# A change to a kernel

A Trainium2 kernel in raw Bass. Each change is traced through the code before it is run; then its result is given, and at the end why.

## The inputs

From the reference program:

~~~python
kernel_name = 'mk_gnn_preln_d1_gnn_r64_4a9130'
~~~

The reference program's inputs, by name, type and shape:

~~~text
x: float32 [50000, 256]
src: int32 [12500]
dst: int32 [12500]
edge_type_2: int32 [12500]
edge_weight: float32 [12500]
L0_gnn_W_src: float32 [256, 256]
L0_gnn_W_dst: float32 [256, 256]
L0_gnn_att_src: float32 [2, 8, 32]
L0_gnn_att_dst: float32 [2, 8, 32]
L0_gnn_bias: float32 [256]
L0_gnn_ln1_g: float32 [256]
L0_gnn_ln1_b: float32 [256]
L0_gnn_ln2_g: float32 [256]
L0_gnn_ln2_b: float32 [256]
L0_gnn_ffn_W1: float32 [1024, 256]
L0_gnn_ffn_b1: float32 [1024]
L0_gnn_ffn_W2: float32 [256, 1024]
L0_gnn_ffn_b2: float32 [256]
~~~

## The kernel

This version passes the check below. Parts that the changes do not touch are left out, as marked.

~~~python
from contextlib import ExitStack
import numpy as np
import concourse.bass as bass
from concourse import mybir
F32 = mybir.dt.float32
F32R = mybir.dt.float32r
I32 = mybir.dt.int32
ALU = mybir.AluOpType
ACT = mybir.ActivationFunctionType
AX = mybir.AxisListType.X
P = 128
TG = 4
GR = TG * P
HEADS = 8
BLOCKS = P // HEADS
EPS = 1e-5
BIG = 1e30
NODES = 50000
class Step:
    def __init__(self, k, off, turn=2):
        self.k, self.off, self.turn = k, off, turn
    def __add__(self, d):
        return Step(self.k, self.off + d, self.turn)
    def __sub__(self, d):
        return Step(self.k, self.off - d, self.turn)
    @property
    def n(self):
        return self.turn * self.k + self.off
    def before(self, bufs):
        return (self.turn // bufs) * self.k + self.off // bufs
    @property
    def half(self):
        return self.before(2)
    @property
    def par(self):
        return self.off % 2
    def exists(self, count):
        return not isinstance(self.n, int) or 0 <= self.n < count
def chunks(j):
    return [Step(j.k, 2 * j.off + q, 2 * j.turn) for q in range(2)]
def wait_count(eng, sem, count):
    if not (isinstance(count, int) and count <= 0):
        eng.wait_ge(sem, count)
AB = 4
# ... lines 45 to 51 stand in the diff
RO = 4
ENDS_KEPT = 4
SPLITS = 9
NB = 4
TURN_AT = (1, 8)
RSTD_AT = (14, 26, 78)
STATS2_AT = 12
RELU2_AT = 26
def steps(eng, body, first, last, lo, hi, turn=2):
    for s in range(first, lo):
        body(Step(0, s, turn))
    if hi > lo:
        with eng.Fori(lo // turn, hi // turn) as k:
            for s in range(turn):
                body(Step(k, s, turn))
    for s in range(max(lo, hi), last):
        body(Step(0, s, turn))
def build(nc, x, ends_cols, next_cols, type_cols, weight_cols, dst_line, w_src_t, w_dst_t,
          att_src, att_dst, bias, g1, b1, g2, b2, g1_cols, b1_cols, w1_t, ffn_b1_cols, w2_t, ffn_b2, out):
    NROWS, D = x.shape
    NT = NODES // P + 1
    NG = (NT + TG - 1) // TG
    NR = NT * P
    NCH = next_cols.shape[1]
    EP = NCH * P
    BW = EP // BLOCKS
    NPAIR = NCH // 2
    C = D // HEADS
    KC = D // P
    F = w1_t.shape[1]
    MF = F // P
    SC = 2 * HEADS
    WV = D + 2 * SC
    EMPTY = EP
    SQ = 32
# ... lines 87 to 95 stand in the diff
    s_type = nc.dram_tensor("s_type", (EP, 1), I32, kind="Internal").ap()
    s_weight = nc.dram_tensor("s_weight", (EP, 1), I32, kind="Internal").ap()
    h_rows = [nc.dram_tensor(f"h_rows_{i}", (GR, D), F32, kind="Internal").ap() for i in range(2)]
    z_rows = [nc.dram_tensor(f"z_rows_{i}", (GR, D), F32, kind="Internal").ap() for i in range(2)]
    x_tiles = x[0:NR].rearrange("(p t) d -> p t d", p=P)
    out_tiles = out[0:NR].rearrange("(p t) d -> p t d", p=P)
    line_row = line.rearrange("e o -> o e")
    with ExitStack() as ctx:
        def sb(name, shape, dt=F32):
            return ctx.enter_context(nc.sbuf_tensor(name, shape, dt))
        def sem(name):
            return ctx.enter_context(nc.semaphore(name))
# ... lines 108 to 116 left out
        node_rows = sb("node_rows", [P, NT], I32)
# ... lines 118 to 135 left out
        arena = sb("arena", [P, ARENA])
        used = [0]
        def part(dims, dt=None):
            n = int(np.prod(dims))
            a = arena[:, used[0]:used[0] + n]
            used[0] += n
            assert used[0] <= ARENA
            if dt is not None:
                a = a.bitcast(dt)
            if len(dims) == 2:
                a = a.rearrange("p (a b) -> p a b", a=dims[0])
            if len(dims) == 3:
                a = a.rearrange("p (a b c) -> p a b c", a=dims[0], b=dims[1])
            return a
        edge_ends = part([NCH, 2], I32)
        src_i, dst_i = edge_ends[:, :, 0], edge_ends[:, :, 1]
        next_i, type_i = part([NCH], I32), part([NCH], I32)
        ew, type_1, type_0, last = (part([NCH]) for _ in range(4))
        dst_f = part([NCH + 1])
# ... lines 155 to 161 stand in the diff
        chunk_base, place_trash = part([1]), part([1])
        chunk_i, fix_pos = part([2], I32), part([1], I32)
        line_ch = part([P + 2], I32)
        line_f = part([P + 2])
        bounds = part([3, NCH])
        firsts, lasts, befores = (bounds[:, n, :] for n in range(3))
        up, down = part([NCH]), part([NCH])
        starts_here, whole, fin_keep, gin_keep = (part([NCH]) for _ in range(4))
        fin_new, gin_new, fin, gin = (part([NCH]) for _ in range(4))
        in_first, in_last, not_first, not_last = (part([P]) for _ in range(4))
        reset_f, reset_b, keep_f, keep_b = (part([P]) for _ in range(4))
        first_n, goes_on, spans, fixed = (part([1]) for _ in range(4))
        edge_max, edge_sum = part([2, HEADS]), part([2, HEADS])
        minus_dst = part([NCH])
        edges_end = used[0]
        src_sc, dst_sc = part([NCH, SC]), part([NCH, 2 * SC])
        msg_out = part([MB, 2, D])
        base = part([4, D])
        msg_late = arena[:, edges_end:edges_end + (SB - SBN) * 2 * D].rearrange("p (a b) -> p a b", b=D)
        assert edges_end + (SB - SBN) * 2 * D <= used[0]
        both = part([2 * NCH, HEADS])
        alpha, own = both[:, 0:NCH, :], both[:, NCH:2 * NCH, :]
        soft = part([NCH, HEADS])
        records_at = used[0]
        cand, scan_a, scan_b = (part([HEADS, P]) for _ in range(3))
        prob = part([2 * HEADS, P])
        rec_out = arena[:, records_at:records_at + 2 * RO * D].rearrange("p (a b) -> p a b", a=2 * RO)
# ... lines 189 to 195 stand in the diff
        used[0] = edges_end
        w_src, w_dst = part([KC, D]), part([KC, D])
        att = part([4, D])
        att_prod = part([D])
        proj_f = part([KC, 2 * SC])
        used[0] = edges_end
        all_dst, all_num = part([EP], I32), part([BW], I32)
        w1, w2, w_lift = part([KC, F]), part([MF, D]), part([KC, D])
        cmp_a = xb[:, 0, :, :].rearrange("p t d -> p (t d)")[:, 0:BW]
        cmp_b = xb[:, 1, :, :].rearrange("p t d -> p (t d)")[:, 0:BW]
        counts = h[:, 0, 0, 0:2 * BLOCKS]
        number_f = h[:, 0, 1, 0:NCH]
        rank_f = h[:, 0, 2, 0:NCH]
# ... lines 209 to 214 stand in the diff
        y, z = part([TG, D]), part([TG, D])
        res = part([2, TG, D])
        u = part([TG, D])
        ob = part([2, TG, D])
        y_stat, y_mv = part([TG, 6]), part([TG, 2])
# ... lines 220 to 222 left out
        hq, zq = part([NQ, KC * SQ]), part([NQ, KC * SQ])
        h_t, z_t = part([KC, GR]), part([KC, GR])
        def pb(name):
            return ctx.enter_context(nc.psum_tensor(name, [P, 2, 512], F32))
        ps_t, ps_x, ps_f, ps_a = pb("ps_t"), pb("ps_x"), pb("ps_f"), pb("ps_a")
        (weights_in, rows_in, cols_in, consts, setup_step, hidden_in, hidden_pe, hidden_made, proj_hi_ready, weights_split, line_in,
         flag_sum, flag_pe, flag_done, all_in, num_ready, rank_step, ranked, moved_copied, sorted_out, sorted_in, in_order,
# ... lines 230 to 236 stand in the diff
         x_res_ready, res_part, res_ready, f_done, act_hi_ready, act_f_ready, act_lo_ready, act_used,
         h_stored, z_stored, h_quarters, z_quarters, h_turned, z_turned,
         u_ready, u_stats, u_prepared, u_scaled, out_step, out_ready) = (sem(n) for n in """
         weights_in rows_in cols_in consts setup_step hidden_in hidden_pe hidden_made proj_hi_ready weights_split line_in
         flag_sum flag_pe flag_done all_in num_ready rank_step ranked moved_copied sorted_out sorted_in in_order
# ... lines 242 to 248 stand in the diff
         x_res_ready res_part res_ready f_done act_hi_ready act_f_ready act_lo_ready act_used
         h_stored z_stored h_quarters z_quarters h_turned z_turned
         u_ready u_stats u_prepared u_scaled out_step out_ready""".split())
        def sem_pair(name):
            return [sem(f"{name}_{i}") for i in range(2)]
        rec_in, stored = (sem_pair(n) for n in ("rec_in", "stored"))
# ... lines 255 to 261 stand in the diff
            b = f.off % XB
            return xb[:, b, :, :] if b < XK else xb_early[:, b - XK, :, :]
        def wide(a, dims):
            return a.to_broadcast(dims)
        def records_stored(eng):
            for i in range(RO):
                eng.wait_ge(agg_stored[i], 16 * ((NPAIR + RO - 1 - i) // RO))
        def loaded(j):
            b = j.off % SB
            return msg_soon[:, 2 * b:2 * b + 2, :] if b < SBN else msg_late[:, 2 * (b - SBN):2 * (b - SBN) + 2, :]
        def load_ends(eng, c):
            to = 2 * (NPAIR - ENDS_KEPT)
            eng.dma_start(fix_ends[c:to:2, :, :], sums[0:EP].rearrange("(j p c) d -> c j p d", p=P, c=2)[c][0:NPAIR - ENDS_KEPT, 0:P:P - 1, :]).then_inc(fix_in, 16)
        def by_quarter(a):
            return a.rearrange("p (q b f) -> p q b f", q=QS, b=KC)
        def by_half(a):
            return a.rearrange("p (b q f) -> p q b f", q=QS, b=KC)
        def acc(i):
            return ps_a if i.par == 0 else ps_t
        def tiles(g):
            return min(TG, NT - TG * g.n)
        def node_buf(g):
            return (g.off + NPAIR) % NB
        def front_stats(eng, f):
# ... lines 286 to 290 left out
            for t in range(TG):
                eng.bn_aggr(mv[:, f.off % 4, t, :], stat[:, t, :]).then_inc(x_stats, 1)
# ... lines 293 to 315 left out
        def front_relu(eng, f):
            eng.wait_ge(x_scaled, f.n // 2 + 1)
            wait_count(eng, xt_turned, KC * (f.n - 1))
            for t in range(TG):
                eng.activation(h[:, f.par, t, :], gather_buf(f)[:, t, :], ACT.Relu,
                               bias=shift[:, f.off % 4, t:t + 1], scale=rstd[:, f.off % 4, t:t + 1]).then_inc(h_ready, 1)
# ... lines 322 to 334 left out
        def front_lo(eng, f):
            wait_count(eng, xs_done, TG * (f.n - 1))
            for k in range(KC):
                eng.wait_ge(xt_hi, KC * f.n + k + 1)
                eng.tensor_tensor(zt[1][:, f.par, k, :], ps_t[:, k, :], zt[0][:, f.par, k, :].bitcast(F32),
                                  ALU.subtract).then_inc(xt_lo, 1)
        def front_project(eng, f, t, c1):
            if t == 0:
                eng.wait_ge(xt_lo, KC * f.n + KC)
            if t < 2:
                wait_count(eng, xs_out, 2 * (f.n - 1) + 1)
                to = ps_x[:, t, 0:c1]
            else:
                wait_count(eng, msg_made, 2 * (f.n - 2) + t - 1)
                wait_count(eng, xs_out, 2 * (f.n - 1))
                to = (ps_f if f.par == 0 else ps_a)[:, t - 2, 0:c1]
            n = 0
            for k in range(KC):
                for a, b in ((0, 0), (0, 1), (1, 0)):
                    ins = eng.matmul(to, zt[a][:, f.par, k, t * P:(t + 1) * P],
# ... lines 355 to 362 left out
        def _(sp):
# ... lines 364 to 368 left out
            def quarter(q):
                return slice(SQ * q, SQ * q + SQ)
            def rows_of(a, q):
                return a.rearrange("(q b f) n -> q f b n", q=QS, b=KC)[q]
            def cols_of(a, q):
                return a.rearrange("o (q b f) -> q f (b o)", q=QS, b=KC)[q]
            for q in range(QS):
# ... lines 376 to 379 left out
            for q in range(QS):
                sp.dma_start(w_lift[quarter(q)], rows_of(w_src_t, q)).then_inc(rows_in, 16)
                sp.dma_start(g1_col[quarter(q)], cols_of(g1, q), allow_slow_non_contiguous=True).then_inc(rows_in, 16)
            for n, a in enumerate((bias, g1, b1, g2, b2, ffn_b2)):
                sp.dma_start(rows[:, n, :], a.to_broadcast([P, D])).then_inc(rows_in, 16)
            sp.wait_ge(line_in, 16)
            sp.wait_ge(in_order, 1)
            sp.dma_start(line_ch[0:NCH, :], bass.AP(line.tensor, 0, [[P, NCH], [1, P + 2]])).then_inc(line_ch_in, 16)
# ... lines 388 to 395 stand in the diff
                    sp.wait_ge(h_ready, TG * (NPAIR - NB + g.n + 1))
                wait_count(sp, nh_ready, TG * (g.n - NB + 1))
                sp.sem_inc(sp_gate, 1)
                wait_count(sp, x_res_ready, g.n - NB + 1)
                sp.dma_start(xb[:, b, 0:tiles(g), :], x_tiles[:, bass.ds(TG * g.n, tiles(g)), :]).then_inc(x_in[b], 16)
            def pair(j):
# ... lines 402 to 404 left out
                sp.dma_start(msgs.rearrange("(j p c) d -> j p c d", p=P, c=2)[j.n],
                             msg_out[:, j.off % MB, :, :]).then_inc(msg_stored[j.off % MB], 16)
# ... lines 407 to 409 left out
            steps(sp, pair, 0, NPAIR, *PAIR_LOOP)
            def load_pair(j):
                if not j.exists(NPAIR):
                    return
                b = j.off % SB
# ... lines 415 to 420 left out
                wait_count(sp, agg_done, j.n + 1 - SB)
                sp.dma_start(loaded(j), msgs.rearrange("(j p c) d -> j p c d", p=P, c=2)[j.n]).then_inc(msg_loaded[b // 2], 16)
            def sum_pair(j):
# ... lines 424 to 426 left out
                b = 2 * (j.off % RO)
# ... lines 428 to 432 left out
                sp.wait_ge(rec_made, j.n + 1)
                if j.n >= NPAIR - ENDS_KEPT:
                    for c in range(2):
                        sp.dma_start(fix_ends[2 * j.n + c:2 * j.n + c + 1, :, :], rec_out[0:P:P - 1, b + c, :]).then_inc(fix_in, 16)
                sp.dma_start(sums[0:EP].rearrange("(j p c) d -> j p c d", p=P, c=2)[j.n],
                             rec_out[:, b:b + 2, :]).then_inc(agg_stored[j.off % RO], 16)
            steps(sp, sum_pair, 1 - SB, NPAIR, *SUM_LOOP)
            def quarters(n, tile, rows_n, stored_n, landed, turned, to):
# ... lines 441 to 444 left out
                for q in range(QS):
                    sp.dma_start(to[SQ * q:SQ * q + SQ, :, :], rows_n[n % 2].rearrange("(j n) (q e) -> q n j e", n=SQ, q=QS)[q]).then_inc(landed, 16)
            def nodes(i):
# ... lines 448 to 456 left out
                if o.exists(NG):
                    sp.wait_ge(out_ready, o.n + 1)
                    sp.dma_start(out_tiles[:, bass.ds(TG * o.n, tiles(o)), :], ob[:, o.par, 0:tiles(o), :]).then_inc(stored[o.par], 16)
            steps(sp, nodes, -1, NG + 1, *NODE_LOOP)
# ... lines 461 to 464 left out
        def _(pool):
            pool.memset(ident[:, :], 0.0).then_inc(consts, 1)
            pool.memset(ones[:, :], 1.0).then_inc(consts, 1)
            pool.memset(eps[:, :], EPS).then_inc(consts, 1)
            pool.memset(minus_half[:, :], -0.5).then_inc(consts, 1)
            pool.memset(node_rows[:, :], EMPTY).then_inc(empty_set, 1)
            pool.iota(target_i, pattern=[[P, NCH]], base=0, channel_multiplier=1).then_inc(consts, 1)
            pool.iota(place_i.rearrange("p (j c) -> p j c", c=2), pattern=[[2 * P, NPAIR], [1, 2]], base=0, channel_multiplier=2).then_inc(consts, 1)
            pool.iota(chunk_i[:, 0:1], pattern=[[1, 1]], base=0, channel_multiplier=1).then_inc(consts, 1)
# ... lines 474 to 480 stand in the diff
                               pattern=[[1, NCH]], channel_multiplier=-1).then_inc(consts, 1)
            pool.affine_select(out=lower, in_=bounds[:, 1, :], compare_op=ALU.is_gt, fill=0.0, base=0,
                               pattern=[[-1, NCH]], channel_multiplier=1).then_inc(consts, 1)
            pool.wait_ge(flag_done, 1)
            pool.wait_ge(line_in, 16)
            pool.wait_ge(cols_in, 16 * 4)
            disorder = pool.value_load(flag_i[0:1, 0:1], min_val=0, max_val=EP)
            with pool.If(disorder > 0):
                pool.wait_ge(weights_split, 2 * KC)
                pool.dma_start(all_dst, line_row[0:1, 1:EP + 1].to_broadcast([P, EP])).then_inc(all_in, 16)
                pool.iota(all_num, pattern=[[1, BW]], base=0, channel_multiplier=0).then_inc(num_ready, 1)
# ... lines 492 to 494 left out
                with pool.Fori(0, NCH) as c:
                    for n, a in enumerate((rank_i, rank1_i, src_i, dst_i, type_i, ew.bitcast(I32))):
                        pool.tensor_copy(moved[:, n:n + 1], a[:, bass.ds(c, 1)]).then_inc(moved_copied, 1)
                    pool.wait_ge(moved_copied, 6 * c + 6)
                    pool.sem_inc(pool_gate, 1)
                    for to, at, n in ((s_src, 0, 2), (line, 1, 3), (s_type, 0, 4), (s_weight, 0, 5)):
                        pool.indirect_dma_start(to, bass.IndirectOffsetOnAxis(ap=moved[:, at:at + 1], axis=0),
# ... lines 502 to 504 left out
                for to, of in ((src_i, s_src), (dst_i, line[1:EP + 1]), (next_i, line[2:EP + 2]), (type_i, s_type),
                               (ew.bitcast(I32), s_weight)):
                    pool.dma_start(to, of.rearrange("(c p) o -> p (c o)", p=P), allow_slow_non_contiguous=True).then_inc(sorted_in, 16)
                pool.wait_ge(sorted_in, 16 * 5)
            pool.memset(flag_f, 0.0).then_inc(in_order, 1)
            def gather(j):
                if not j.exists(NPAIR):
                    return
                b = j.off % XB
                for t in range(TG):
                    wait_count(pool, h_ready, TG * (j.n - XB) + t + 1)
                    at = edge_ends[:, 2 * j.n + t % 2, 1 - t // 2:2 - t // 2]
                    pool.indirect_dma_start(gather_buf(j)[:, t, :], None, x,
                                            bass.IndirectOffsetOnAxis(ap=at, axis=0)).then_inc(gathered[b], 16)
# ... lines 519 to 528 stand in the diff
                wait_count(pool, nh_ready, TG * (g.n - 1))
                pool.tensor_tensor(n_rstd[:, g.par, :], n_var[:, g.par, :], minus_half[:, 0:TG], ALU.pow).then_inc(n_pow, 1)
                pool.wait_ge(n_pow, g.n + 1)
                pool.tensor_tensor(n_shift[:, g.par, :], n_mm[:, g.par, :], n_rstd[:, g.par, :], ALU.mult).then_inc(n_scaled, 1)
            def pair(j):
                gather(j)
# ... lines 535 to 547 stand in the diff
                pool.sem_inc(pool_gate, 1)
                for t in range(tiles(g)):
                    at = node_rows[:, TG * g.n + t:TG * g.n + t + 1]
                    pool.indirect_dma_start(rec[:, g.par, t, :], None, sums,
                                            bass.IndirectOffsetOnAxis(ap=at, axis=0)).then_inc(rec_in[g.par], 16)
            def first_rstd(n):
# ... lines 554 to 561 left out
            def input_residual(n):
                b = node_buf(n)
                pool.wait_ge(x_in[b], 16 * (n.before(NB) + 1))
                wait_count(pool, out_ready, n.n - NB + 1)
                pool.tensor_tensor(x_res[:, n.off % NB], xb[:, b, :, :], wide(rows[:, 4:5, :], [P, TG, D]), ALU.add).then_inc(x_res_ready, 1)
            def first_residual(n):
                pool.wait_ge(z_ready, n.n + 1)
                wait_count(pool, u_ready, 2 * (n.n - 1))
                if n.n == 0:
                    for t in range(TG):
                        ins = pool.tensor_tensor(by_quarter(res[:, n.par, t, :]), by_half(z[:, t, :]), by_quarter(rows[:, 1, :]), ALU.mult)
# ... lines 573 to 577 left out
            def input_lo(a):
                pool.wait_ge(nt_hi, KC * a.n + KC)
                pool.tensor_tensor(xt[1][:, :, :], h_t, xt[0][:, :, :].bitcast(F32), ALU.subtract).then_inc(nt_lo, KC)
            def z_rest(n):
                pool.wait_ge(zt_hi, KC * n.n + KC)
                pool.tensor_tensor(zt[1][:, n.par, :, :], z_t, zt[0][:, n.par, :, :].bitcast(F32), ALU.subtract).then_inc(zt_lo, KC)
# ... lines 584 to 604 left out
                if n.n > 1 and n.exists(NG):
                    z_rest(n)
            input_residual(Step(0, 0, 4))
            pool.wait_ge(fix_made, 1)
            records_stored(pool)
            pool.wait_ge(empty_stored, 16)
# ... lines 611 to 617 stand in the diff
            steps(pool, nodes, -1, NG + 1, *NODE_LOOP)
        @block.scalar
        def _(act):
            act.dma_start(w_src, w_src_t.rearrange("(k p) n -> p k n", p=P)).then_inc(weights_in, 16)
# ... lines 622 to 628 stand in the diff
            for k in range(KC):
                act.wait_ge(setup_step, 8 * k + 8)
                act.copy(proj[0][:, k, D:WV], proj_f[:, k, :]).then_inc(proj_hi_ready, 1)
            def ffn_hi():
                act.wait_ge(setup_step, 16 + KC + 1 + D // SQ)
                for k in range(KC):
# ... lines 635 to 638 left out
            def pair(j):
# ... lines 640 to 646 left out
                if j.exists(NPAIR):
                    act.wait_ge(xs_done, TG * j.n + 2)
                    wait_count(act, msg_made, 2 * (j.n - 1))
                    act.copy(base[:, 2 * j.par:2 * j.par + 2, :], ps_x[:, :, 0:D])
# ... lines 651 to 655 left out
            steps(act, pair, -4, NPAIR, *PAIR_LOOP)
            def input_relu(a):
# ... lines 658 to 660 left out
                for t in range(TG):
                    to, of = h[:, a.par, t, :], xb[:, node_buf(a), t, :]
                    act.activation(by_half(to) if a.n < 2 else to, by_quarter(of) if a.n < 2 else of, ACT.Relu,
# ... lines 664 to 669 left out
            act.activation(prob[0:NCH], prob[0:NCH], ACT.Exp).then_inc(exp_ready, 1)
            act.activation(unread[:, :], ones[:, :], ACT.Gelu)
            def equals(j):
                act.wait_ge(line_turned, j.n + 1)
                wait_count(act, agg_done, j.n - 1)
                two = slice(2 * j.par, 2 * j.par + 2)
                for q in range(2):
                    act.activation(distance[:, 2 * j.par + q, :], ps_f[:, j.par, q * P:(q + 1) * P], ACT.Abs,
                                   bias=minus_dst[:, 2 * j.n + q:2 * j.n + q + 1], scale=1.0).then_inc(distance_made, 1)
                act.wait_ge(distance_made, 2 * j.n + 2)
                act.activation(eq[:, two, :], distance[:, two, :], ACT.Relu, bias=ones[:, :], scale=-1.0).then_inc(eq_ready, 1)
# ... lines 681 to 695 left out
            def first_norm(n):
# ... lines 697 to 700 left out
                for t in range(TG):
                    to, of = z[:, t, :], y[:, t, :]
                    ins = act.activation(by_half(to) if n.n == 0 else to, by_quarter(of) if n.n == 0 else of, ACT.Identity, bias=y_shift[:, t:t + 1],
# ... lines 704 to 732 left out
            def sum_pair(j):
# ... lines 734 to 736 left out
                if j.n == RELU2_AT:
                    input_relu(Step(0, 2, 4))
            act.wait_ge(masks_made, 1)
            steps(act, sum_pair, 0, NPAIR, *SUM_LOOP)
            steps(act, nodes, -1, NG, *NODE_LOOP)
        @block.vector
        def _(dve):
            def link(ins, s, n):
# ... lines 745 to 752 stand in the diff
            dve.tensor_copy(flag_i[0:1, :], ps_a[0:1, 0, 0:1]).then_inc(flag_done, 1)
            dve.wait_ge(weights_in, 16 * 6)
            n = 0
            for k in range(KC):
                for v in range(4):
                    w = w_src if v < 2 else w_dst
                    link(dve.tensor_tensor(att_prod, w[:, k, :], att[:, v, :], ALU.mult), setup_step, n + 1)
                    link(dve.tensor_reduce(proj_f[:, k, v * HEADS:(v + 1) * HEADS], att_prod.rearrange("p (h c) -> p h c", h=HEADS),
                                           AX, ALU.add), setup_step, n + 2)
                    n += 2
            for c0, c1, of in ((0, D, w_src), (D, WV, proj_f)):
                for k in range(KC):
                    dve.wait_ge(proj_hi_ready, k + 1 if c0 == 0 else KC + k + 1)
                    dve.tensor_tensor(proj[1][:, k, c0:c1], of[:, k, :], proj[0][:, k, c0:c1].bitcast(F32), ALU.subtract).then_inc(weights_split, 1)
            def ffn_scale():
                dve.wait_ge(rows_in, 16 * (7 + 2 * QS))
# ... lines 769 to 771 left out
                for q in range(QS):
                    for k in range(KC):
                        p, c = slice(SQ * q, SQ * q + SQ), SQ * (KC * q + k)
                        dve.tensor_tensor(w_lift[p, k, c:c + SQ], w_lift[p, k, c:c + SQ], ident[p, p], ALU.add).then_inc(setup_step, 1)
            def ffn_lo():
                dve.wait_ge(proj_hi_ready, 4 * KC + 1)
                for k in range(KC):
                    dve.tensor_tensor(lift[1][:, k, :], w_lift[:, k, :], lift[0][:, k, :].bitcast(F32), ALU.subtract).then_inc(weights_split, 1)
                for k in range(KC):
                    dve.tensor_tensor(ffn1[1][:, k, :], w1[:, k, :], ffn1[0][:, k, :].bitcast(F32), ALU.subtract).then_inc(weights_split, 1)
                dve.tensor_tensor(ffn2[1][:, :, :], w2, ffn2[0][:, :, :].bitcast(F32), ALU.subtract).then_inc(weights_split, 1)
            link(dve.tensor_copy(dst_f[:, 1:NCH + 1], dst_i), flag_sum, 4)
            disorder = dve.value_load(flag_i[0:1, 0:1], min_val=0, max_val=EP)
            with dve.If(disorder > 0):
                dve.tensor_copy(number_f, target_i).then_inc(rank_step, 1)
                dve.wait_ge(all_in, 16)
                dve.wait_ge(num_ready, 1)
                with dve.Fori(0, NCH) as c:
                    ops = 3 * BLOCKS + 1
                    mine, num = dst_f[:, bass.ds(c + 1, 1)], number_f[:, bass.ds(c, 1)]
                    for q in range(BLOCKS):
# ... lines 793 to 800 left out
                    dve.wait_ge(rank_step, ops * c + 3 * BLOCKS + 1)
                    dve.tensor_reduce(rank_f[:, bass.ds(c, 1)], counts, AX, ALU.add).then_inc(rank_step, 1)
                dve.wait_ge(rank_step, (3 * BLOCKS + 1) * NCH + 1)
                dve.tensor_copy(rank_i, rank_f).then_inc(ranked, 1)
                dve.tensor_scalar(rank1_i, rank_f, 1.0, None, ALU.add).then_inc(ranked, 1)
            dve.wait_ge(in_order, 1)
            dve.tensor_copy(dst_f[:, 1:NCH + 1], dst_i).then_inc(target_step, 1)
            dve.tensor_copy(type_1, type_i).then_inc(target_step, 1)
            dve.tensor_tensor(last, dst_i, next_i, ALU.not_equal).then_inc(target_step, 1)
# ... lines 810 to 818 stand in the diff
                dve.wait_ge(xs_out, 2 * j.n + 2)
                for q in range(2):
                    dve.scalar_tensor_tensor(out=msg_out[:, j.off % MB, q, :], in0=src[:, q, 0:D], scalar=ew[:, 2 * j.n + q:2 * j.n + q + 1],
                                             in1=base[:, 2 * j.par + q, :], op0=ALU.mult, op1=ALU.subtract).then_inc(msg_made, 1)
            def input_stats(g):
                b = node_buf(g)
                dve.wait_ge(x_in[b], 16 * (g.before(NB) + 1))
# ... lines 826 to 835 left out
            def pair(j):
# ... lines 837 to 840 left out
                if (j + 5).exists(NPAIR):
                    dve.wait_ge(gathered[(j + 5).off % XB], 64 * ((j + 5).before(XB) + 1))
# ... lines 843 to 850 left out
                if j.n == -4:
                    dve.wait_ge(bounds_turned, 1)
                    dve.tensor_copy(bounds, ps_x[:, 0, 0:3 * NCH].rearrange("p (a c) -> p a c", a=3)).then_inc(bounds_step, 1)
                    dve.wait_ge(hidden_in, 16 * (1 + 2 * QS))
# ... lines 855 to 904 left out
            def masks_carried():
# ... lines 906 to 911 left out
                step(dve.memset(fin[0:HEADS, 0:1], -BIG))
                step(dve.memset(gin[0:HEADS, NCH - 1:NCH], -BIG))
                step(dve.tensor_scalar(first_n[C], first_n[C], 2.0, -2.0, ALU.mult, ALU.add))
                step(dve.tensor_scalar(flag_i[C], chunk_i[C, 0:1], 1, None, ALU.bitwise_and))
            def masks_fixed():
                settle()
                step(dve.tensor_scalar(fixed[C], fixed[C], -1.0, 1.0, ALU.mult, ALU.add))
                step(dve.tensor_copy(flag_f[C], flag_i[C]))
# ... lines 920 to 922 left out
                step(dve.scalar_tensor_tensor(out=first_n[C], in0=flag_f[C], scalar=float(1 - P), in1=first_n[C], op0=ALU.mult, op1=ALU.add))
                settle()
                step(dve.tensor_tensor(first_n[C], first_n[C], place_trash[C], ALU.subtract))
# ... lines 926 to 929 left out
            t0, t1 = (wide(a.rearrange("p (c o) -> p c o", o=1), [P, NCH, HEADS]) for a in (type_0, type_1))
            def scores(c0, c1):
                at = slice(c0, c1)
                dve.wait_ge(xs_out, c1)
                step(dve.tensor_tensor(alpha[:, at], src_sc[:, at, 0:HEADS], dst_sc[:, at, SC:SC + HEADS], ALU.add))
                step(dve.tensor_tensor(soft[:, at], src_sc[:, at, HEADS:SC], dst_sc[:, at, SC + HEADS:2 * SC], ALU.add))
                step(dve.tensor_tensor(own[:, at], dst_sc[:, at, 0:HEADS], dst_sc[:, at, SC:SC + HEADS], ALU.add))
# ... lines 937 to 946 left out
            score_ends = {to - (to == NPAIR): (2 * of, 2 * to) for of, to in zip([0] + stops, stops)}
            steps(dve, pair, -5, NPAIR, *PAIR_LOOP)
# ... lines 949 to 957 left out
            def scan(to, mask, of, first, op0, op1, turn=1):
                for hd in range(HEADS):
                    dve.tensor_tensor_scan(to[C, hd, ::turn], mask[C, ::turn], of[C, hd, ::turn], first, op0, op1).then_inc(scan_step, 1)
                ticks[0] += HEADS
# ... lines 962 to 970 left out
            dve.tensor_tensor(gin_new[0:HEADS, 0:NCH - 1], ps_f[0:HEADS, 0, 1:NCH], starts_here[0:HEADS, 1:NCH], ALU.add).then_inc(scan_step, 1)
            dve.tensor_tensor(fin_new[0:HEADS, 1:NCH], ps_f[0:HEADS, 0, P:P + NCH - 1], starts_here[0:HEADS, 1:NCH], ALU.add).then_inc(scan_step, 1)
            ticks[0] += 2
            dve.wait_ge(scan_step, ticks[0])
            dve.tensor_tensor_scan(fin[0:HEADS, 1:NCH], fin_keep[0:HEADS, 1:NCH], fin_new[0:HEADS, 1:NCH], -BIG, ALU.add, ALU.max).then_inc(carry_ready, 1)
            flip = lambda a: a[0:HEADS, 0:NCH - 1][:, ::-1]
            dve.tensor_tensor_scan(flip(gin), flip(gin_keep), flip(gin_new), -BIG, ALU.add, ALU.max).then_inc(carry_ready, 1)
            dve.wait_ge(carry_turned, 1)
            tick(dve.tensor_copy(edge_max[C], ps_f[C, 1, 0:2 * HEADS].rearrange("p (a h) -> p a h", a=2)))
            for n, a in enumerate((not_first, not_last)):
                for hd in range(HEADS):
                    dve.scalar_tensor_tensor(out=scan_b[C, hd, :], in0=a[C], scalar=edge_max[C, n, hd:hd + 1], in1=scan_b[C, hd, :],
                                             op0=ALU.add, op1=ALU.max).then_inc(scan_step, 1)
                ticks[0] += HEADS
                dve.wait_ge(scan_step, ticks[0])
            dve.tensor_tensor(edge_p[C], turned(ps_t), scan_b[C], ALU.subtract).then_inc(diff_ready, 1)
            dve.tensor_tensor(own_p[C], turned(ps_x), scan_b[C], ALU.subtract).then_inc(diff_ready, 1)
# ... lines 988 to 993 left out
            tick(dve.tensor_copy(edge_sum[C], ps_f[C, 0, 0:2 * HEADS].rearrange("p (a h) -> p a h", a=2)))
            for n, a in enumerate((in_first, in_last)):
                for hd in range(HEADS):
                    dve.scalar_tensor_tensor(out=own_p[C, hd, :], in0=a[C], scalar=edge_sum[C, n, hd:hd + 1], in1=own_p[C, hd, :],
                                             op0=ALU.mult, op1=ALU.add).then_inc(scan_step, 1)
                ticks[0] += HEADS
# ... lines 1000 to 1007 left out
            def weigh(j):
                b = j.off % SB
                dve.wait_ge(msg_loaded[b // 2], 32 * j.before(SB) + (32 if (j - j.n % 2 + 1).exists(NPAIR) else 16))
                m = loaded(j).rearrange("p c (h d) -> p c h d", h=HEADS)
                dve.tensor_tensor(m, m, alpha[:, 2 * j.n:2 * j.n + 2, :].rearrange("p c (h o) -> p c h o", o=1).to_broadcast([P, 2, HEADS, D // HEADS]),
                                  ALU.mult).then_inc(vals_ready, 1)
            def record(j):
                dve.wait_ge(agg_done, j.n + 1)
                wait_count(dve, agg_stored[j.off % RO], 16 * j.before(RO))
                dve.tensor_tensor(rec_out[:, 2 * (j.off % RO):2 * (j.off % RO) + 2, :], ps_a[:, j.par, :].rearrange("p (c d) -> p c d", c=2),
                                  wide(rows[:, 0:1, :], [P, 2, D]), ALU.add).then_inc(rec_made, 1)
# ... lines 1019 to 1047 left out
            def turn(n, landed, of, to, turned):
                dve.wait_ge(landed, 64 * (n + 1))
                dve.transpose(to.rearrange("p k n -> p (k n)"), of.rearrange("p j (k f) -> p k j f", k=KC)).then_inc(turned, 1)
# ... lines 1051 to 1056 left out
            def input_lo(a):
                for k in range(KC):
                    dve.wait_ge(nt_hi, KC * a.n + k + 1)
                    dve.tensor_tensor(xt[1][:, k, :], ps_t[:, k, :], xt[0][:, k, :].bitcast(F32), ALU.subtract).then_inc(nt_lo, 1)
            def z_rest(n):
                for k in range(KC):
                    dve.wait_ge(zt_hi, KC * n.n + k + 1)
                    dve.tensor_tensor(zt[1][:, n.par, k, :], ps_t[:, k, :], zt[0][:, n.par, k, :].bitcast(F32),
                                      ALU.subtract).then_inc(zt_lo, 1)
# ... lines 1066 to 1083 left out
            def centre(o):
                for t in range(TG):
                    dve.scalar_tensor_tensor(out=u[:, t, :], in0=u[:, t, :], scalar=u_mv[:, t, 0:1], in1=rows[:, 3, :],
                                             op0=ALU.subtract, op1=ALU.mult).then_inc(out_step, 1)
            def finish(o):
# ... lines 1089 to 1092 left out
                for t in range(TG):
                    ins = dve.scalar_tensor_tensor(out=ob[:, o.par, t, :], in0=u[:, t, :], scalar=u_rstd[:, t:t + 1],
                                                   in1=x_res[:, o.off % NB, t, :], op0=ALU.mult, op1=ALU.add)
                ins.then_inc(out_ready, 1)
            def act_rest(i, m):
# ... lines 1098 to 1100 left out
                dve.tensor_tensor(act_lo[:, m % AB, :], ps_f[:, m % 2, :], act_hi[:, m % AB, :].bitcast(F32),
                                  ALU.subtract).then_inc(act_lo_ready, 1)
            def nodes(i):
# ... lines 1104 to 1136 left out
                if back:
                    finish(o)
                if on:
                    act_rest(i, 6)
                if on and front:
                    lift_add(a)
# ... lines 1143 to 1151 stand in the diff
            dve.tensor_tensor(fix_rec[C], ps_a[C, 0, 0:D], fix_ends[C, 0, :], ALU.add).then_inc(fix_made, 1)
# ... lines 1153 to 1159 stand in the diff
            for m in range(MF):
                for k in range(KC):
                    ins = pe.matmul(ps_a[:, 1, m:m + 1], w1[:, k, m * P:(m + 1) * P], b1_col[:, k:k + 1],
                                    start=(k == 0), stop=(k == KC - 1))
            ins.then_inc(hidden_pe, 1)
# ... lines 1165 to 1178 left out
            steps(pe, pair, -1, NPAIR, *PAIR_LOOP)
            pe.wait_ge(alpha_ready, 1)
            pe.wait_ge(xt_lo, KC * NPAIR)
            for of, to in ((alpha, ps_t), (own, ps_x)):
                for hd in range(HEADS):
                    ins = pe.transpose(to[0:NCH, hd // 4, (hd % 4) * P:(hd % 4 + 1) * P], of[:, :, hd], ident[:, :])
# ... lines 1185 to 1187 left out
            pe.transpose(ps_f[0:HEADS, 0, 0:NCH], scan_b[0:NCH, :, 0], ident[0:NCH, 0:NCH])
            pe.transpose(ps_f[0:HEADS, 0, P:P + NCH], scan_b[0:NCH, :, P - 1], ident[0:NCH, 0:NCH]).then_inc(ends_turned, 1)
            pe.wait_ge(carry_ready, 2)
            pe.transpose(ps_f[0:NCH, 1, 0:HEADS], fin[0:HEADS, :], ident[0:HEADS, 0:HEADS])
            pe.transpose(ps_f[0:NCH, 1, HEADS:2 * HEADS], gin[0:HEADS, :], ident[0:HEADS, 0:HEADS]).then_inc(carry_turned, 1)
            pe.wait_ge(sums_ready, 1)
            pe.matmul(ps_f[0:NCH, 0, 0:HEADS], up[0:NCH, :], scan_b[0:NCH, :, P - 1], start=True, stop=True, skip_group_check=True)
            pe.matmul(ps_f[0:NCH, 0, HEADS:2 * HEADS], down[0:NCH, :], scan_b[0:NCH, :, 0], start=True, stop=True, skip_group_check=True).then_inc(sums_carried, 1)
# ... lines 1196 to 1200 left out
            def line(j):
                wait_count(pe, distance_made, 2 * (j.n - 1))
                for q in range(2):
                    at = 2 * j.n + q + 1
                    ins = pe.transpose(ps_f[:, j.par, q * P:(q + 1) * P], dst_f[:, at:at + 1].to_broadcast([P, P]), ident[:, :])
                ins.then_inc(line_turned, 1)
            def sum_pair(j):
                if (j + 1).exists(NPAIR):
                    line(j + 1)
                if j.exists(NPAIR):
                    pe.wait_ge(eq_ready, j.n + 1)
                    pe.wait_ge(vals_ready, j.n + 1)
                    wait_count(pe, rec_made, j.n - 1)
# ... lines 1214 to 1216 left out
                    ins.then_inc(agg_done, 1)
# ... lines 1218 to 1234 left out
            def ffn2_piece(i, m):
# ... lines 1236 to 1238 left out
                for t in range(tiles(i)):
# ... lines 1240 to 1242 left out
                    to = acc(i)[:, t // 2, (t % 2) * D:(t % 2 + 1) * D]
                    pe.matmul(to, act_hi[:, m % AB, cols], ffn2[0][:, m, :], start=(m == 0 and t % 2 == 0), stop=False, skip_group_check=True)
                    pe.matmul(to, act_hi[:, m % AB, cols], ffn2[1][:, m, :], start=False, stop=False, skip_group_check=True)
                    ins = pe.matmul(to, act_lo[:, m % AB, cols], ffn2[0][:, m, :], start=False, stop=(m == MF - 1), skip_group_check=True)
# ... lines 1247 to 1254 left out
            def lift_tile(a, t):
# ... lines 1256 to 1261 left out
                to = ps_x[:, t // 2, (t % 2) * D:(t % 2 + 1) * D]
                j = 0
                for k in range(KC):
                    for b, c in ((0, 0), (0, 1), (1, 0)):
                        ins = pe.matmul(to, xt[b][:, k, t * P:(t + 1) * P], lift[c][:, k, :],
# ... lines 1267 to 1295 left out
            steps(pe, sum_pair, -1, NPAIR, *SUM_LOOP)
            pe.wait_ge(fix_step, 1)
            pe.wait_ge(rec_made, NPAIR)
            pe.matmul(ps_a[0:NCH, 0, 0:D], up[0:NCH, :], fix_ends[0:NCH, 1, :], start=True, stop=True).then_inc(fix_pe, 1)
            steps(pe, nodes, -1, NG + 1, *NODE_LOOP)
def kernel(x, src, dst, edge_type_2, edge_weight, L0_gnn_W_src, L0_gnn_W_dst, L0_gnn_att_src, L0_gnn_att_dst,
# ... lines 1302 to 1318 left out
    put = {
        "x": np.concatenate([a["x"], np.zeros((rows - n, d), a["x"].dtype)]),
        "ends_cols": np.stack([columns(padded(a["src"], n)), columns(dst_p)], axis=-1).reshape(P, -1),
# ... lines 1322 to 1342 left out
    args = {k: nc.dram_tensor(f"in_{k}", v.shape, mybir.dt.from_np(v.dtype), kind="ExternalInput").ap()
            for k, v in put.items()}
    out = nc.dram_tensor("out_0", (rows, d), F32, kind="ExternalOutput").ap()
# ... lines 1346 to 1348 left out
~~~

## The check

Each version is built for the chip and then run in the instruction-level simulator with its race detector on. The run must end, and the outputs must be finite and agree with the reference within bounds. A version can fail by a data race, a semaphore race, a deadlock, NaN or inf, wrong values, a read of memory that it has not written, or a refusal by the build. The simulator fills memory that was never written with NaN and refuses most reads of bytes that still belong to an earlier tile.

## Change 1, to the kernel above

~~~diff
--- before.py
+++ after.py
@@ -45,7 +45,7 @@
 LAG = 2
 XB = 8
 XK = 4
-RB = 4
+DUMPS = 7
 MB = 4
 SB = 20
 SBN = 6
@@ -87,9 +87,9 @@
     QS = P // SQ
     NQ = GR // SQ
     assert NB == XK and (XB - XK) * TG * D == 2 * AB * GR and (NPAIR - NB) % XB > XK and NPAIR % XB == 1
-    assert D == KC * P and NODES < NR <= NROWS and NCH % 2 == 0 and NCH < P and EP % BLOCKS == 0 and NPAIR > RELU2_AT and NCH > RSTD_AT[2] and D == 2 * P and QS * KC * SQ == D
+    assert NCH % DUMPS == 0 and D == KC * P and NODES < NR <= NROWS and NCH % 2 == 0 and NCH < P and EP % BLOCKS == 0 and NPAIR > RELU2_AT and NCH > RSTD_AT[2] and D == 2 * P and QS * KC * SQ == D
     sums = nc.dram_tensor("sums", (EP + P, D), F32, kind="Internal").ap()
-    row_of = [nc.dram_tensor(f"row_of_{i}", (NROWS + P, 1), I32, kind="Internal").ap() for i in range(RB)]
+    row_of = nc.dram_tensor("row_of", (NROWS + DUMPS * P, 1), I32, kind="Internal").ap()
     msgs = nc.dram_tensor("msgs", (EP, D), F32, kind="Internal").ap()
     line = nc.dram_tensor("line", (EP + 2, 1), I32, kind="Internal").ap()
     s_src = nc.dram_tensor("s_src", (EP, 1), I32, kind="Internal").ap()
@@ -155,7 +155,8 @@
         target_f = part([NCH])
         records = part([NCH, 2], I32)
         target_i, place_i = records[:, :, 0], records[:, :, 1]
-        trash, flag_f = part([1]), part([1])
+        flag_f = part([1])
+        dump_f = part([NCH])
         flag_i = part([1], I32)
         g1_col, b1_col = part([KC]), part([KC])
         upper, lower = part([NCH]), part([NCH])
@@ -189,7 +190,6 @@
         assert 2 * RO * D <= 2 * HEADS * P
         fix_ends = prob[:, 0:4, :].rearrange("p (a h) e -> p a (h e)", a=2)
         fix_rec = prob[:, 4:6, :].rearrange("p h e -> p (h e)")
-        other_rows = prob[:, 6:2 * HEADS, :].rearrange("p h e -> p (h e)")[:, 0:(RB - 1) * NT].bitcast(I32).rearrange("p (b t) -> p b t", b=RB - 1)
         edge_p, own_p = prob[:, 0:HEADS, :], prob[:, HEADS:2 * HEADS, :]
         distance, eq = part([4, P]), part([4, P])
         msg_soon = part([2 * SBN, D])
@@ -209,6 +209,7 @@
         rank_i = h[:, 0, 3, 0:NCH].bitcast(I32)
         rank1_i = h[:, 1, 3, 0:NCH].bitcast(I32)
         moved = h[:, 1, 2, 0:6].bitcast(I32)
+        dump_i = h[:, 1, 0, 0:NCH].bitcast(I32)
         used[0] = 0
         rec = part([2, TG * D]).rearrange("p b (t d) -> p b t d", t=TG)
         x_res = part([NB, TG * D]).rearrange("p b (t d) -> p b t d", t=TG)
@@ -230,7 +231,7 @@
          cols_ready, rows_cleared, empty_set, empty_stored, stat_step, x_stats, x_root, x_pow, x_rstd, x_scaled,
          h_ready, xt_turned, xt_hi, xt_lo, xs_done, xs_out, msg_made, alpha_ready, alpha_turned, alpha_copied, line_ch_in, bounds_step, bounds_turned, mask_step, masks_made,
          scan_step, ends_ready, ends_turned, carry_ready, carry_turned, diff_ready, exp_ready, sums_ready, sums_carried, coef_ready, coef_turned, coef_out,
-         vals_ready, line_turned, distance_made, eq_ready, agg_done, rec_made, fix_in, fix_step, fix_pe, fix_made, fix_stored, target_ready, target_step, node_rows_set,
+         vals_ready, line_turned, distance_made, eq_ready, agg_done, rec_made, fix_in, fix_step, fix_pe, fix_made, fix_stored, target_ready, target_step,
          sp_gate, pool_gate, dve_gate, node_rows_in,
          n_stats, n_prepared, n_pow, n_scaled, nh_ready, nt_turned, nt_hi, nt_lo, lifted,
          y_made, y_stats, y_prepared, y_pow, y_scaled, z_ready, zt_turned, zt_hi, zt_lo,
@@ -242,7 +243,7 @@
          cols_ready rows_cleared empty_set empty_stored stat_step x_stats x_root x_pow x_rstd x_scaled
          h_ready xt_turned xt_hi xt_lo xs_done xs_out msg_made alpha_ready alpha_turned alpha_copied line_ch_in bounds_step bounds_turned mask_step masks_made
          scan_step ends_ready ends_turned carry_ready carry_turned diff_ready exp_ready sums_ready sums_carried coef_ready coef_turned coef_out
-         vals_ready line_turned distance_made eq_ready agg_done rec_made fix_in fix_step fix_pe fix_made fix_stored target_ready target_step node_rows_set
+         vals_ready line_turned distance_made eq_ready agg_done rec_made fix_in fix_step fix_pe fix_made fix_stored target_ready target_step
          sp_gate pool_gate dve_gate node_rows_in
          n_stats n_prepared n_pow n_scaled nh_ready nt_turned nt_hi nt_lo lifted
          y_made y_stats y_prepared y_pow y_scaled z_ready zt_turned zt_hi zt_lo
@@ -255,7 +256,7 @@
         msg_stored = [sem(f"msg_stored_{i}") for i in range(MB)]
         agg_stored = [sem(f"agg_stored_{i}") for i in range(RO)]
         x_in = [sem(f"x_in_{i}") for i in range(NB)]
-        rows_stored = [sem(f"rows_stored_{i}") for i in range(RB)]
+        rows_stored = [sem(f"rows_stored_{i}") for i in range(DUMPS)]
         gathered = [sem(f"gathered_{i}") for i in range(XB)]
         msg_loaded = [sem(f"msg_loaded_{i}") for i in range(SB // 2)]
         def gather_buf(f):
@@ -388,8 +389,7 @@
             sp.wait_ge(empty_set, 1)
             sp.wait_ge(rows_in, 16 * (7 + 2 * QS))
             sp.dma_start(sums[EMPTY:EMPTY + P, :], rows[:, 0, :]).then_inc(empty_stored, 16)
-            for i in range(RB):
-                sp.dma_start(row_of[i][0:NR, :].rearrange("(p t) o -> p (t o)", p=P), node_rows[:, :]).then_inc(rows_cleared, 16)
+            sp.dma_start(row_of[0:NR, :].rearrange("(p t) o -> p (t o)", p=P), node_rows[:, :]).then_inc(rows_cleared, 16)
             def load_nodes(g):
                 b = node_buf(g)
                 if g.n < NB:
@@ -474,7 +474,8 @@
             pool.iota(chunk_i[:, 1:2], pattern=[[1, 1]], base=EP + 1, channel_multiplier=1).then_inc(consts, 1)
             pool.memset(bounds, 1.0).then_inc(consts, 1)
             pool.iota(flag_i, pattern=[[1, 1]], base=NROWS, channel_multiplier=1).then_inc(consts, 1)
-            pool.wait_ge(consts, 10)
+            pool.iota(dump_i.rearrange("p (a b) -> p a b", b=DUMPS), pattern=[[0, NCH // DUMPS], [P, DUMPS]], base=NROWS, channel_multiplier=1).then_inc(consts, 1)
+            pool.wait_ge(consts, 11)
             pool.affine_select(out=ident[:, :], in_=ident[:, :], compare_op=ALU.not_equal, fill=1.0, base=0,
                                pattern=[[-1, P]], channel_multiplier=1).then_inc(consts, 1)
             pool.affine_select(out=upper, in_=bounds[:, 0, :], compare_op=ALU.is_gt, fill=0.0, base=0,
@@ -519,10 +520,10 @@
             def place(c):
                 if c.n in RSTD_AT:
                     input_rstd(Step(0, RSTD_AT.index(c.n), 4))
-                b = c.off % RB
-                wait_count(pool, rows_stored[b], 16 * c.before(RB))
+                b = c.n % DUMPS
+                wait_count(pool, rows_stored[b], 16 * (c.n // DUMPS))
                 pool.sem_inc(pool_gate, 1)
-                pool.indirect_dma_start(row_of[b], bass.IndirectOffsetOnAxis(ap=records[:, c.n, 0:1], axis=0),
+                pool.indirect_dma_start(row_of, bass.IndirectOffsetOnAxis(ap=records[:, c.n, 0:1], axis=0),
                                         records[:, c.n, 1:2], None).then_inc(rows_stored[b], 16)
             def input_rstd(g):
                 pool.wait_ge(n_prepared, 2 * g.n + 2)
@@ -535,13 +536,11 @@
             pool.wait_ge(in_order, 1)
             steps(pool, pair, 0, NPAIR, *PAIR_LOOP)
             pool.wait_ge(target_ready, 1)
-            pool.wait_ge(rows_cleared, 16 * RB)
-            steps(pool, place, 0, NCH, NCH, NCH, RB)
-            for i in range(RB):
-                pool.wait_ge(rows_stored[i], 16 * ((NCH + RB - 1 - i) // RB))
-            pool.wait_ge(rec_made, 1)
-            for to, of in zip([node_rows[:, :]] + [other_rows[:, i, :] for i in range(RB - 1)], row_of):
-                pool.dma_start(to, of[0:NR, :].rearrange("(p t) o -> p (t o)", p=P)).then_inc(node_rows_in, 16)
+            pool.wait_ge(rows_cleared, 16)
+            steps(pool, place, 0, NCH, NCH, NCH)
+            for i in range(DUMPS):
+                pool.wait_ge(rows_stored[i], 16 * (NCH // DUMPS))
+            pool.dma_start(node_rows[:, :], row_of[0:NR, :].rearrange("(p t) o -> p (t o)", p=P)).then_inc(node_rows_in, 16)
             def gather_records(g):
                 wait_count(pool, rec_in[g.par], 64 * g.half)
                 wait_count(pool, y_made, 2 * (g.n - 1))
@@ -611,7 +610,7 @@
             pool.wait_ge(masks_made, 1)
             pool.indirect_dma_start(sums, bass.IndirectOffsetOnAxis(ap=fix_pos[0:NCH, :], axis=0), fix_rec[0:NCH, :], None).then_inc(fix_stored, 16)
             input_residual(Step(0, 1, 4))
-            pool.wait_ge(node_rows_set, RB - 1)
+            pool.wait_ge(node_rows_in, 16)
             pool.wait_ge(fix_stored, 16)
             for g in range(2):
                 gather_records(Step(0, g, 4))
@@ -622,7 +621,7 @@
             act.dma_start(w_dst, w_dst_t.rearrange("(k p) n -> p k n", p=P)).then_inc(weights_in, 16)
             for n, a in enumerate((att_src[0:1], att_src[1:2], att_dst[0:1], att_dst[1:2])):
                 act.dma_start(att[:, n, :], a.to_broadcast([P, D])).then_inc(weights_in, 16)
-            act.wait_ge(consts, 13)
+            act.wait_ge(consts, 14)
             act.wait_ge(weights_in, 16 * 6)
             for k in range(KC):
                 act.copy(proj[0][:, k, 0:D], w_src[:, k, :]).then_inc(proj_hi_ready, 1)
@@ -745,8 +744,8 @@
                 ins.then_inc(s, 1)
                 dve.wait_ge(s, n)
             dve.wait_ge(cols_in, 16 * 4)
-            dve.wait_ge(consts, 13)
-            link(dve.tensor_copy(trash, flag_i), flag_sum, 1)
+            dve.wait_ge(consts, 14)
+            link(dve.tensor_copy(dump_f, dump_i), flag_sum, 1)
             link(dve.tensor_tensor(target_f, dst_i, next_i, ALU.is_gt), flag_sum, 2)
             dve.tensor_reduce(flag_f, target_f, AX, ALU.add).then_inc(flag_sum, 1)
             dve.wait_ge(flag_pe, 1)
@@ -810,9 +809,9 @@
             dve.wait_ge(target_step, 3)
             dve.tensor_scalar(type_0, type_1, -1.0, 1.0, ALU.mult, ALU.add).then_inc(cols_ready, 1)
             link(dve.tensor_scalar(minus_dst, dst_f[:, 1:NCH + 1], -1.0, None, ALU.mult), target_step, 4)
-            link(dve.tensor_scalar(target_f, dst_f[:, 1:NCH + 1], trash, None, ALU.subtract), target_step, 5)
+            link(dve.tensor_tensor(target_f, dst_f[:, 1:NCH + 1], dump_f, ALU.subtract), target_step, 5)
             link(dve.tensor_tensor(target_f, target_f, last, ALU.mult), target_step, 6)
-            dve.tensor_scalar(target_i, target_f, trash, None, ALU.add).then_inc(target_ready, 1)
+            dve.tensor_tensor(target_i, target_f, dump_f, ALU.add).then_inc(target_ready, 1)
             def message(j):
                 src = ps_f if j.par == 0 else ps_a
                 wait_count(dve, msg_stored[j.off % MB], 16 * j.before(MB))
@@ -1143,9 +1142,6 @@
                 if on:
                     act_rest(i, 7)
             steps(dve, sum_pair, 0, NPAIR + 1, *SUM_LOOP)
-            dve.wait_ge(node_rows_in, 16 * RB)
-            for i in range(RB - 1):
-                link(dve.tensor_tensor(node_rows[:, :], node_rows[:, :], other_rows[:, i, :], ALU.min), node_rows_set, i + 1)
             dve.wait_ge(fix_in, 16 * (2 + 2 * ENDS_KEPT))
             dve.tensor_tensor(fix_ends[C, 1, :], fix_ends[C, 1, :], rows[C, 0, :], ALU.subtract).then_inc(fix_step, 1)
             dve.wait_ge(fix_pe, 1)
@@ -1153,7 +1149,7 @@
             steps(dve, nodes, -1, NG + 1, *NODE_LOOP)
         @block.tensor
         def _(pe):
-            pe.wait_ge(consts, 13)
+            pe.wait_ge(consts, 14)
             pe.wait_ge(flag_sum, 3)
             pe.matmul(ps_a[0:1, 0, 0:1], flag_f, ones[:, :], start=True, stop=True).then_inc(flag_pe, 1)
             pe.wait_ge(hidden_in, 16 * (1 + 2 * QS))
~~~

### Trace

1. The hunks in order:
 - Constants: `RB = 4` becomes `DUMPS = 7`.
 - Assert: adds `NCH % DUMPS == 0`. `row_of` becomes one DRAM tensor of NROWS + 896 rows instead of four.
 - Arena: `trash` (1 column) goes, and `dump_f = part([NCH])` comes in after `flag_f`.
 - `other_rows` (a view of `prob`) goes. `dump_i` is a view of `h[:, 1, 0, 0:NCH]`.
 - Semaphores: `node_rows_set` goes, `rows_stored` has 7 entries.
 - sp: one clearing DMA instead of four.
 - pool: a new iota, `consts` 10→11. `place` uses `c.n % DUMPS`. `rows_cleared` 16. `rec_made` wait removed, one read-back DMA, then `node_rows_in` 16 awaited.
 - act, dve, pe: `consts` 13→14. dve: `target_f` and `target_i` use `dump_f`; the min merge is removed.

2. Shape values. NPAIR % 8 == 1, 78 < NCH < 128 and NCH = 2*NPAIR leave NCH = 82, 98 or 114. Of these only 98 divides by 7, so the new assert can hold only with NCH = 98, NPAIR = 49. D = 256, KC = 2, TG*D = 1024. Whether the data give 98 is in omitted lines; the choice of 7 fits it.

3. Does `consts` count right? Four memsets (ident, ones, eps, minus_half), four iotas (target, place, two chunk), the bounds memset and the flag_i iota make 10. The dump iota makes 11, and three affine_selects make 14. `node_rows` counts on `empty_set`. All four waits agree.

4. Are the dump indices right and in bounds? The pattern `[[0, 14], [P, 7]]` with base NROWS and multiplier 1 gives NROWS + p + 128*(c % 7). c=0: NROWS+p; c=6: NROWS+768+p; c=7: NROWS+p again; c=97: 97%7=6. The largest is NROWS+895, inside NROWS+896. Values near 50000 are exact in fp32, so `(dst - dump)*last + dump` is exact.

5. Can two scatters in flight write one row? With sorted edges a node has one `last` edge, so real rows are unique. Dump rows repeat only at c+7, where `wait_count(pool, rows_stored[b], 16 * (c.n // DUMPS))` asks 16 at c=7 and 208 at c=97, each meaning every earlier use of that semaphore has landed. At the end each semaphore reaches 16*14 = 224, as waited. These addresses are disjoint.

6. `dump_i` in `h`: who else writes those bytes? `rank1_i` and `moved` are in other t rows. dve copies it to `dump_f` before `flag_done`, which pool awaits before any gather, so the relu writes to `h` come later.

7. Arena layout, since everything after `dump_f` moves by 98 − 1 = 97 columns. Old ends: edge_ends 196, next/type 392, four columns 784, dst_f 883, target_f 981, records 1177, trash, flag_f, flag_i 1180, g1/b1 1184, upper/lower 1380, chunk_base and place_trash 1382, chunk_i 1384, fix_pos 1385, line_ch 1515, line_f 1645, bounds 1939. So `up` was 1939..2036 and `down` 2037..2134. Now `up` is 2036..2133. ARENA itself is in omitted lines, so whether the 388 bytes fit cannot be summed.

8. The late phase starts again with `used[0] = 0`: `rec = part([2, TG*D])` is 0..2047, and `x_res = part([NB, TG*D])` follows at 2048. `x_res[:, 0]` is 2048..3071. Before, `up` ended at 2036, below 2048. Now columns 2048..2133 of `up` (86 of its 98 columns) lie under `x_res[:, 0]`. Is `up` still read when that is written?

9. Last read of `up`: pe, after `steps(pe, sum_pair, ...)`, waits `fix_step` 1 and `rec_made` NPAIR, then issues `pe.matmul(ps_a[0:NCH, 0, 0:D], up[0:NCH, :], fix_ends[0:NCH, 1, :], ...).then_inc(fix_pe, 1)`. dve then makes `fix_rec` and signals `fix_made`.

10. Write of `x_res[:, 0]`: pool runs `input_residual(Step(0, 0, 4))` and only after it `pool.wait_ge(fix_made, 1)`. Inside, the waits are `x_in[b]` (loaded by sp after `h_ready`) and `out_ready` with count 0 − 4 + 1 < 0, which is dropped. Neither follows the fix matmul. Earlier pool waits, `target_ready`, `rows_cleared`, `rows_stored` and n_prepared in `input_rstd`, cannot follow it either. n_prepared for group 2 perhaps orders pool behind a middle sum pair (the line is omitted), but not behind pair 48 and `fix_pe`. The write and the matmul's read of `up` are therefore unordered. The Trainium skill's overview page says the engines run in parallel and synchronise only through semaphores, so no queue order helps.

11. Would the values also go wrong? If pool writes first, the fix matmul takes x + ffn_b2 as weights in place of the 0/1 matrix, and the carry of chunk-boundary rows is wrong. Pool has about 98 scatters to issue while PE runs 49 pairs, so either order is conceivable; a detector needs only the missing order.

12. The removed `pool.wait_ge(rec_made, 1)` guarded `other_rows` in `prob` and also put pool behind the scan phase on dve, whose `starts_here`, `fin_keep` and `fin` now fall in 2232..3015, also under `x_res[:, 0]`. That ordering now rests on omitted stats lines; a second possible exposure.

13. Remaining places. `node_rows` is overwritten by the read-back after `rows_cleared` 16, meaning its earlier reader has landed. `gather_records` follows `node_rows_in` 16. `rec` over `records` and `fix_pos` is written after `fix_stored` 16. These close.

14. Weighing: the scatter scheme itself is sound. The fault is the 97-column shift that pushes `up` across column 2048 under `x_res[:, 0]`, which pool writes with no wait after PE's last read. It is unordered on every schedule; wrong boundary sums are a consequence on some. An arena overflow at build stays open but unshown. The forecast is a data race reported between pool's tensor_tensor into `x_res` and PE's fix matmul reading `up`.

Verdict before the run: it fails with a data race (chance of passing: 6 in 100).

### Result

The version failed with a data race.

~~~text
RaceCondition: Single-core race (core 0)
READ(arena) without proper synchronization with prior op WRITE(arena) which is Pool instruction #323, but this READ is only synchronized with Pool instructions through #301.
Prior Instruction I-4086 :  PL TensorTensor wait:S[x_in_1]>=16 out=[dt.float32@arena_set+2048:[[23552, 128], [1, 1024]]] in=[dt.float32@xb_set+1024:[[4096, 128], [1, 1024]], dt.float32@rows_set+1024:[[1536, 128], [0, 4], [1, 256]]] op=AluOpType.add  update:S[x_res_ready]++1
Current Instruction I-28427 :  PE Matmult wait:S[rec_made]>=49 out=[dt.float32@ps_a_set:[[1024, 98], [1, 256]]] in=[dt.float32@arena_set+17630:[[23552, 98], [1, 256]], dt.float32@arena_set+2036:[[23552, 98], [1, 98]]] start_tensor_calc=True stop_tensor_calc=True tile_size=(128, 128) tile_position=(0, 0)  update:S[fix_pe]++1
~~~

## Trying a fix

Step 8 found this fault, and steps 9 and 10 supply its two sides. Pool I-4086 writes x_res[:, 0] at arena 2048 to 3071; PE I-28427 reads up at 2036 to 2133. The cause is dump_f's place, so dump_f moves behind minus_dst.

~~~diff
--- before.py
+++ after.py
@@ -157,5 +157,4 @@
         target_i, place_i = records[:, :, 0], records[:, :, 1]
         flag_f = part([1])
-        dump_f = part([NCH])
         flag_i = part([1], I32)
         g1_col, b1_col = part([KC]), part([KC])
@@ -175,4 +174,5 @@
         edge_max, edge_sum = part([2, HEADS]), part([2, HEADS])
         minus_dst = part([NCH])
+        dump_f = part([NCH])
         edges_end = used[0]
         src_sc, dst_sc = part([NCH, SC]), part([NCH, 2 * SC])
~~~

up becomes 1938 to 2035, clear of x_res, and minus_dst ends at 4075. dump_f takes 4076 to 4173; its last read precedes target_ready, which pool awaits before writing x_res. edges_end stays 4174, so the space total is unchanged. Buffers behind it remain 97 columns off their old places, and the removed rec_made wait could expose a later race in left-out lines. The failing run reached the fix matmul, which makes both less likely. Chance of passing: 86 in 100.

The patched version passed the check.

The run confirms that the named overlap was the only fault the check met; the patched version was not run on a chip. The patch cures it: `up` leaves the bytes of `x_res[:, 0]`. No wait is added, and the single `row_of` table and seven dump blocks stay, so no overlap or part of the change is given up. Buffers from `src_sc` on stay shifted, and passed so. By the printed lines, issuing `input_residual(Step(0, 0, 4))` after `pool.wait_ge(fix_made, 1)` would also order the two accesses, but pool would write `x_res[:, 0]` only after the fix; that was not run.

## Why change 1 failed

The deciding rule, from the code and the message: bytes reused by another engine need a semaphore between the last read and the write. Before the change `up` ended below 2048. Only `rec` covered it, and its gathers follow `fix_stored`, hence the fix matmul. The patched version has that protection again, one column lower. The skill's overview says engines synchronise only through semaphores, so on a chip PE could use overwritten weights (not run).

The trace in hindsight. Steps 7 to 10 decided it, and both offsets and both instructions were confirmed.

False in step 11: "takes x + ffn_b2 as weights". `rows[:, 4:5, :]` is index 4 of `(bias, g1, b1, g2, b2, ffn_b2)`, loaded from b2; the message's rows_set+1024 is 4 × 256.

Step 11's "0/1 matrix" and step 12's exposure rested on left-out lines. The patched version also lacks the `rec_made` wait and still has `starts_here` and its neighbours under `x_res[:, 0]`. It passed, so the checker found those accesses ordered. Step 7's doubt over ARENA is settled: the failing version was built and ran as far as the race.

To carry over. When a change adds, removes, moves or resizes a part in a bump-allocated arena that a later phase lays out again from 0, recompute the offsets of all parts behind it and, for each that crosses into another late buffer, find what orders its last use before that buffer's first write; between engines that is a semaphore wait, direct or through a chain of waits.
